# A change to a kernel

A Trainium2 kernel in raw Bass. Each change is traced through the code before it is run; then its result is given, and at the end why.

## The inputs

From the reference program:

~~~python
kernel_name = 'mk_conv_attn_hybrid_d2_conv_nchw512_r2_e72106'
~~~

The reference program's inputs, by name, type and shape:

~~~text
x: float32 [4, 256, 32, 32]
L0_conv_wq: float32 [32, 256]
L0_conv_bq: float32 [32]
L0_conv_wk: float32 [32, 256]
L0_conv_bk: float32 [32]
L0_conv_wv: float32 [256, 256]
L0_conv_bv: float32 [256]
L0_conv_gamma: float32 [1]
L1_attn_W1: float32 [256, 256]
L1_attn_W2: float32 [256, 256]
L1_attn_bias: float32 [256]
L1_ffn_expert_sel: float32 [32, 256]
L1_ffn_keys: float32 [32, 256, 64]
L1_ffn_values: float32 [32, 64, 256]
~~~

## The kernel

This version passes the check below. Parts that the changes do not touch are left out, as marked.

~~~python
import concourse.bass as bass
from concourse import mybir
from contextlib import ExitStack
import itertools
F32 = mybir.dt.float32
F32R = mybir.dt.float32r
BF16 = mybir.dt.bfloat16
I32 = mybir.dt.int32
U32 = mybir.dt.uint32
ALU = mybir.AluOpType
ACT = mybir.ActivationFunctionType
AX = mybir.AxisListType
P = 128
B, C, H, W = 4, 256, 32, 32
HW = H * W
N = B * HW
TB = HW // P
NT = N // P
CH = C // P
QK = C // 8
WT = P // H
KB = W // WT
REACH = 32
NE, HID = 32, 64
CAP = N + P
ROW = C + 2
ID, WEIGHT = C, C + 1
SLOT_TILES = 2 * N // P + NE
MIN_FULL = (2 * N - NE * (P - 1)) // P
GROUP = 4
NB = 4
BLK = 8
LN_EPS = 1e-5
PB = NE * (P // BLK) // P
PR = NE * BLK // P
PLAN_WARM = 8
FIRST_WARM = 13
WARM = 26
PADROW = 2 * N
S_AV, S_MIX, S_NORM2, S_ROUTE, S_POS = 1, 2, 3, 4, 5
LAST = S_POS
def attention_moe(nc, x_cm, x_tok, wqT, bq, wkT, bk, wvT, bv, gamma, w1, w2, bias, selT, keys, values, out):
    slots_d = nc.dram_tensor("slot_rows", [NE * CAP + P, ROW], F32, kind="Internal").ap()
    pair_d = nc.dram_tensor("expert_outputs", [2 * N, C], F32, kind="Internal").ap()
    with ExitStack() as ctx:
        def sb(name, shape, dt=F32):
            return ctx.enter_context(nc.sbuf_tensor(name, shape, dt))
        def ps(name, shape, dt=F32):
            return ctx.enter_context(nc.psum_tensor(name, shape, dt))
        def sem(name):
            return ctx.enter_context(nc.semaphore(name))
        wqk = sb("wqk", [P, CH, 2 * QK])
        bqk = sb("bqk", [2 * QK, 1])
        wv = sb("wv", [P, CH, C])
        gbv = sb("gbv", [P, C])
        gam = sb("gam", [P, 1])
        w12_hi = sb("w12_hi", [P, 2, CH, C], F32R)
        w12_lo = sb("w12_lo", [P, 2, CH, C], F32R)
        biasb = sb("biasb", [P, C])
        sels = sb("sels", [P, CH, NE])
        keys_s = sb("keys_s", [P, CH, NE, HID])
        values_s = sb("values_s", [HID, NE, C])
        ident = sb("ident", [P, P])
        band = sb("band", [P, P + REACH])
        upper = sb("upper", [P, P], BF16)
        ones_b = sb("ones_b", [P, P], BF16)
        ones_f = sb("ones_f", [P, 2 * NE])
        warm = sb("warm", [P, 512], BF16)
        iota_e2 = sb("iota_e2", [P, 2, NE])
        iota_e = iota_e2[:, 0, :]
        lbase = sb("lbase", [P, 2, NE])
        ebase = lbase[:, 0, :]
        iota_p = sb("iota_p", [P, 1])
        out_ids = sb("out_ids", [P, NT, 2], I32)
        pad_rows = sb("pad_rows", [P, BLK, ROW])
        half_neg = sb("half_neg", [P, 1])
        xc_or_xin = sb("xc_or_xin", [P, max(2 * CH * HW, NB * GROUP * ROW)])
        xc = xc_or_xin[:, 0:2 * CH * HW].rearrange("p (b a n) -> p b a n", b=2, a=CH)
        q_s = sb("q_s", [P, W, WT, H])
        k_s = sb("k_s", [P, 2, KB, W])
        vT = sb("vT", [P, 2, KB, C])
        xt = sb("xt", [P, 4, C])
        prob = sb("prob", [P, 2, KB * WT, W])
        gmax = sb("gmax", [P, 2, WT * KB])
        gsum = sb("gsum", [P, 2, WT * KB])
        ginv = sb("ginv", [P, 2, WT * KB])
        t1 = sb("t1", [P, 2, C])
        t1b = sb("t1b", [P, 2, C])
# ... lines 89 to 107 left out
        hot = sb("hot", [P, 2, 2, NE])
        hotb = sb("hotb", [P, 2, NE], BF16)
        seen = sb("seen", [P, NE], BF16)
        spot = sb("spot", [P, 2, NE])
        picked = sb("picked", [P, 2, 2, NE])
# ... lines 113 to 127 left out
        pick_r = sb("pick_r", [P, PR, NE])
        off_b = sb("off_b", [P, PB])
        off_r = sb("off_r", [P, PR])
        tmp_b = sb("tmp_b", [P, 2, PB, NE])
        tmp_r = sb("tmp_r", [P, 2, PR, NE])
        ends = sb("ends", [P, 4, NE])
        ebase_b = sb("ebase_b", [P, 2, NE])
        eoff_r = sb("eoff_r", [P, NE])
        pad_b = sb("pad_b", [P, 2, PB])
        pad_r = sb("pad_r", [P, 2, PR])
        over_b = sb("over_b", [P, PB])
        over_r = sb("over_r", [P, PR])
        pad_b_i = sb("pad_b_i", [P, PB], I32)
        pad_r_i = sb("pad_r_i", [P, PR], I32)
        sched = sb("sched", [P, 2])
        sums = sb("sums", [P, 2])
        i128 = sb("i128", [P, 1])
        used = sb("used", [P, 1])
        term = sb("term", [P, 2])
        junk = sb("junk", [P, 2, 2 * NE])
        sched_i = sb("sched_i", [1, 2, P], I32)
        xin = xc_or_xin[:, 0:NB * GROUP * ROW].rearrange("p (b k r) -> p b k r", b=NB, k=GROUP)
        dest = sb("dest", [P, NB, GROUP], I32)
        wgt = sb("wgt", [P, NB, GROUP])
        uT = prob.rearrange("p b j v -> p b (j v)")[:, 0].rearrange("p (k a n) -> p k a n", k=GROUP, a=CH)
        kk = q_s[:, W // 4:W // 2].rearrange("p w g h -> p (w g h)").rearrange(
            "p (b k a n) -> p b k a n", b=2, k=GROUP, a=CH)
        hT = q_s[0:HID, 0:W // 4].rearrange("p w g h -> p (w g h)").rearrange("p (b k n) -> p b k n", b=2, k=GROUP)
        yb = vT[:, :, :, :].rearrange("p a (b k) n -> p (a b) k n", k=GROUP)
        E = ps("E", [P, WT * KB * W])
        bank = {i: ps(f"bank{i}", [P, 512]) for i in range(2, 8)}
        av_p = bank[2][:, 0:C]
        mix_p = bank[3][:, :].rearrange("p (a s n) -> p a s n", a=CH, s=2)
        h_p = bank[4][:, 0:C]
        t2_p = bank[5][:, 0:C].rearrange("p (a n) -> p a n", a=CH)
        lg_p = bank[6][:, 0:NE]
        pos_p = bank[6][:, NE:2 * NE]
        first_qk_p = [E[:, c * 512:(c + 1) * 512] for c in range(2)]
        v_banks = [2, 3, 4, 5, 6, 7]
        cnt_p = bank[6][:, 0:NE]
        sched_p = bank[2][0:1, 0:2 * P]
        T_p = [E[:, q * 512:(q + 1) * 512].rearrange("p (k a n) -> p k a n", k=2, a=CH) for q in range(2)]
        H_p = [bank[2 + q][0:HID, 0:2 * P].rearrange("p (k n) -> p k n", k=2) for q in range(2)]
        Y_p = [bank[6 + q][:, :].rearrange("p (k n) -> p k n", k=2) for q in range(2)]
        ld_wproj, ld_wmix, ld_bcast, ld_keys = sem("ld_wproj"), sem("ld_wmix"), sem("ld_bcast"), sem("ld_keys")
        ld_xc = [sem(f"ld_xc{i}") for i in range(2)]
        ld_xt = [sem(f"ld_xt{i}") for i in range(4)]
        pick_step, q_zero, spare_done, warm_ready = sem("pick_step"), sem("q_zero"), sem("spare_done"), sem("warm_ready")
        const_raw, const_done, gbv_done = sem("const_raw"), sem("const_done"), sem("gbv_done")
        qk_mm, q_out, k_out, v_mm, v_out = sem("qk_mm"), sem("q_out"), sem("k_out"), sem("v_mm"), sem("v_out")
        e_mm, max_done, centred, exp_done = sem("e_mm"), sem("max_done"), sem("centred"), sem("exp_done")
        sum_done, inv_done, prob_done, av_mm = sem("sum_done"), sem("inv_done"), sem("prob_done"), sem("av_mm")
        t1_done, bn1_done, mv1_done, ve1_done = sem("t1_done"), sem("bn1_done"), sem("mv1_done"), sem("ve1_done")
        rstd1_done, u1_done, t1b_done = sem("rstd1_done"), sem("u1_done"), sem("t1b_done")
        w_hi_done, w_lo_done, uh_hi_done = sem("w_hi_done"), sem("w_lo_done"), sem("uh_hi_done")
        mix_mm, uh_out, h_mm, t2_done = sem("mix_mm"), sem("uh_out"), sem("h_mm"), sem("t2_done")
        bn2_done, mv2_done, ve2_done, rstd2_done = sem("bn2_done"), sem("mv2_done"), sem("ve2_done"), sem("rstd2_done")
        u2_done, u2_copied, u2T_mm, u2T_out = sem("u2_done"), sem("u2_copied"), sem("u2T_mm"), sem("u2T_out")
        lg_mm, ex_done, ex1_done, sig_done = sem("lg_mm"), sem("ex_done"), sem("ex1_done"), sem("sig_done")
        top_done, topi_done, topf_done, hot_done = sem("top_done"), sem("topi_done"), sem("topf_done"), sem("hot_done")
        hotb_done, pos_mm, seen_done, spot_done = sem("hotb_done"), sem("pos_mm"), sem("seen_done"), sem("spot_done")
        slotf_done, slot_done, cols_done = sem("slotf_done"), sem("slot_done"), sem("cols_done")
        scattered = [sem(f"scattered{i}") for i in range(4)]
        cnt_mm, plan, padr_done = sem("cnt_mm"), sem("plan"), sem("padr_done")
        sched_done, sched_mm, sched_out, pads_filled = sem("sched_done"), sem("sched_mm"), sem("sched_out"), sem("pads_filled")
        ld_rows = [sem(f"ld_rows{i}") for i in range(NB)]
        nmr1_done, nmr2_done, pads_done = sem("nmr1_done"), sem("nmr2_done"), sem("pads_done")
        cols_out, T_mm, T_out, H_mm, hid_out = sem("cols_out"), sem("T_mm"), sem("T_out"), sem("H_mm"), sem("hid_out")
        keys_out, Y_mm, y_out_a, y_out_v = sem("keys_out"), sem("Y_mm"), sem("y_out_a"), sem("y_out_v")
        y_sent = [sem(f"y_sent{i}") for i in range(NB)]
        ld_pair = [sem(f"ld_pair{i}") for i in range(NB * GROUP // 2)]
        half_sum, out_sum = sem("half_sum"), sem("out_sum")
        stored = sem("stored")
        def after(eng, s, n):
            if not isinstance(n, int) or n > 0:
                eng.wait_ge(s, n)
        def computed(eng, value):
            if isinstance(value, int):
                return value
            reg = eng.alloc_register(f"wait_value_{next(number)}")
            eng.reg_mov(reg, value)
            return eng.snap(reg)
        def loaded(eng, regs, words, largest):
            eng.reg_load(regs, words)
            return [eng.snap(r, min_val=0, max_val=largest) for r in regs]
        number = itertools.count()
        ITER = SLOT_TILES // (NB * GROUP)
        FIRST = MIN_FULL // (NB * GROUP)
        def over_groups(eng, step, between=None):
            for i in range(FIRST):
                for g in range(NB):
                    step(i, g, i == 0 and g == 0, False)
            if between:
                between()
            with eng.Fori(FIRST, ITER - 1) as i:
                for g in range(NB):
                    step(i, g, False, False)
            for g in range(NB):
                step(ITER - 1, g, False, g == NB - 1)
        def following(i, g):
            return (i, g + 1) if g < NB - 1 else (i + 1, 0)
        def pairs(i, g):
            return i * (2 * NB) + 2 * g
        def groups(i, g):
            return i * NB + g
        def dma_count(i):
            return i * (16 * GROUP)
        CG = 2
        CHUNKS = NT // CG
        DEPTH = NB * GROUP // CG
        pair_buf = [yb.rearrange("p b k n -> p (b k) n").rearrange("p (d t) n -> p d t n", t=CG),
                    xc_or_xin[:, 0:NB * GROUP * C].rearrange("p (d t n) -> p d t n", t=CG, n=C)]
        def proj_work(s):
            b, j = s // TB + 1, s % TB
            if b >= B:
                return None
            return b, j, ([j - (TB - 2)] if j >= TB - 2 else [])
        def qk_bank(b, c):
            return first_qk_p[c] if b == 0 else bank[7]
        def v_bank(b, j):
            return bank[v_banks[j % len(v_banks)]] if b == 0 else bank[7]
        def v_no(b, j):
            return b * KB + j
        block = ctx.enter_context(nc.Block())
        @block.sync
        def _(sp):
# ... lines 254 to 267 left out
            for t in range(NT):
# ... lines 269 to 273 left out
                sp.dma_start(xt[:, t % 4, :], x_tok[t * P:(t + 1) * P, :]).then_inc(ld_xt[t % 4], 16)
                b = t // TB + 2
                if t % TB == 4 and 2 <= b < B:
                    sp.wait_ge(v_mm, v_no(b - 2, KB - 1) + 1)
                    sp.wait_ge(qk_mm, 2 * (b - 1))
                    sp.dma_start(xc[:, b % 2, :, :],
                                 x_cm[:, b * HW:(b + 1) * HW].rearrange(half, p=P)).then_inc(ld_xc[b % 2], 16)
            sp.wait_ge(const_done, 1)
            sp.dma_start(slots_d[NE * CAP:NE * CAP + P, :], pad_rows[:, 0, :]).then_inc(spare_done, 16)
            sp.wait_ge(spare_done, 16)
# ... lines 284 to 287 left out
            def load_group(i, g, first, last):
                start = loaded(sp, starts, sched_i[0:1, 1, bass.ds(i * (NB * GROUP) + g * GROUP, GROUP)], NE * CAP)
                done = computed(sp, pairs(i, g) - 2 * NB + 2)
                sp.wait_ge(sched_out, 1)
                if not (isinstance(i, int) and i == 0):
                    sp.wait_ge(T_mm, done)
                    sp.wait_ge(cols_out, done)
                for k in range(GROUP):
                    sp.dma_start(xin[:, g, k, :], slots_d[bass.ds(start[k], P), :]).then_inc(ld_rows[g], 16)
# ... lines 297 to 307 left out
        def _(pool):
            g = nc.gpsimd
            g.memset(q_s[:, :, :, :], 0.0).then_inc(q_zero, 1)
            g.memset(ident[:, :], 0.0).then_inc(const_raw, 1)
            g.memset(upper[:, :], 1.0).then_inc(const_raw, 1)
            g.iota(band[:, :], pattern=[[1, P + REACH]], base=0, channel_multiplier=-1,
                   allow_small_or_imprecise_dtypes=True).then_inc(const_raw, 1)
            g.memset(pad_rows[:, :, :], 0.0).then_inc(const_raw, 1)
            g.memset(half_neg[:, :], -0.5)
            g.memset(ones_b[:, :], 1.0)
            g.memset(ones_f[:, :], 1.0)
            g.memset(seen[:, :], 0.0)
            g.iota(iota_e2[:, :, :], pattern=[[0, 2], [1, NE]], base=0, channel_multiplier=0, allow_small_or_imprecise_dtypes=True)
            g.iota(ebase[:, :], pattern=[[CAP, NE]], base=0, channel_multiplier=0, allow_small_or_imprecise_dtypes=True)
            g.iota(iota_p[:, :], pattern=[[0, 1]], base=0, channel_multiplier=1, allow_small_or_imprecise_dtypes=True)
            g.iota(i128[:, :], pattern=[[0, 1]], base=0, channel_multiplier=P, allow_small_or_imprecise_dtypes=True)
            for cols, pick, per in ((PB, pick_b, P // BLK), (PR, pick_r, BLK)):
                g.memset(pick[:, :, :], 1.0).then_inc(pick_step, 1)
# ... lines 326 to 332 left out
            g.iota(ebase_b[:, 0, :], pattern=[[CAP // BLK - P // BLK, NE]], base=0, channel_multiplier=0,
                   allow_small_or_imprecise_dtypes=True)
            g.iota(ebase_b[:, 1, :], pattern=[[CAP // BLK, NE]], base=0, channel_multiplier=0,
                   allow_small_or_imprecise_dtypes=True)
            g.iota(eoff_r[:, :], pattern=[[-BLK, NE]], base=0, channel_multiplier=0, allow_small_or_imprecise_dtypes=True)
            g.iota(off_b[:, :], pattern=[[P, PB]], base=0, channel_multiplier=1, allow_small_or_imprecise_dtypes=True)
            g.iota(off_r[:, :], pattern=[[P, PR]], base=0, channel_multiplier=1, allow_small_or_imprecise_dtypes=True)
            g.iota(out_ids[:, :, :], pattern=[[P, NT], [N, 2]], base=0, channel_multiplier=1).then_inc(const_raw, 1)
            pool.wait_ge(const_raw, 5)
# ... lines 342 to 350 left out
            g.affine_select(out=band[:, :], in_=band[:, :], compare_op=ALU.is_ge, fill=0.0, base=REACH,
                            pattern=[[-1, P + REACH]], channel_multiplier=1).then_inc(const_done, 1)
            def layer_norm_factors(t, mv, mv_done, rstd, used, ve_done, rstd_done, nmr_done):
                pool.wait_ge(mv_done, t + 1)
                after(pool, used, t - 1)
                g.tensor_scalar(rstd[:, t % 2, 0:1], mv[:, t % 2, 1:2], LN_EPS, None, ALU.add).then_inc(ve_done, 1)
                pool.wait_ge(ve_done, t + 1)
                g.tensor_tensor(rstd[:, t % 2, 1:2], rstd[:, t % 2, 0:1], half_neg[:, :], ALU.pow).then_inc(rstd_done, 1)
                pool.wait_ge(rstd_done, t + 1)
                g.tensor_scalar(rstd[:, t % 2, 2:3], mv[:, t % 2, 0:1], rstd[:, t % 2, 1:2], -1.0,
                                ALU.mult, ALU.mult).then_inc(nmr_done, 1)
            def scatter_rows(t, r):
                g.indirect_dma_start(
                    out=slots_d, out_offset=bass.IndirectOffsetOnAxis(ap=slot[:, t % 4, r:r + 1], axis=0),
                    in_=rows[:, t % 4, r, :], in_offset=None).then_inc(scattered[t % 4], 16)
            for s in range(NT + LAST + 1):
# ... lines 367 to 385 left out
                if t < NT:
                    pool.wait_ge(inv_done, t + 1)
                    g.tensor_tensor(prob[:, t % 2], prob[:, t % 2],
                                    ginv[:, t % 2].unsqueeze(2).to_broadcast([P, WT * KB, W]),
                                    ALU.mult).then_inc(prob_done, 1)
                t = s - S_POS
# ... lines 392 to 398 left out
            def fill_block(c):
                g.indirect_dma_start(
                    out=blocks_d, out_offset=bass.IndirectOffsetOnAxis(ap=pad_b_i[:, c:c + 1], axis=0),
                    in_=pad_rows[:, :, :].rearrange("p k c -> p (k c)"), in_offset=None,
                    bounds_check=NE * CAP // BLK - 1, oob_is_err=False).then_inc(pads_done, 16)
            def fill_row(c):
                g.indirect_dma_start(
                    out=slots_d, out_offset=bass.IndirectOffsetOnAxis(ap=pad_r_i[:, c:c + 1], axis=0),
                    in_=pad_rows[:, 0, :], in_offset=None,
                    bounds_check=NE * CAP - 1, oob_is_err=False).then_inc(pads_done, 16)
            fills = [(fill_block, c) for c in range(PB)] + [(fill_row, c) for c in range(PR)]
            def send_group(i, gr):
                copied = computed(pool, pairs(i, gr) + 2)
                for k in range(GROUP):
                    weighted = computed(pool, pairs(i, gr) + (k % 2 + 1))
                    pool.wait_ge(sched_out, 1)
                    pool.wait_ge(cols_out, copied)
                    pool.wait_ge(y_out_a if k < 2 else y_out_v, weighted)
                    g.indirect_dma_start(
                        out=pair_d, out_offset=bass.IndirectOffsetOnAxis(ap=dest[:, gr, k:k + 1], axis=0),
                        in_=yb[:, gr, k, :], in_offset=None,
                        bounds_check=2 * N - 1, oob_is_err=False).then_inc(y_sent[gr], 16)
            def pool_group(i, gr, first, last):
                send_group(i, gr)
                if isinstance(i, int) and i == 0:
                    for fill, c in fills[2 * gr:2 * gr + 2]:
                        fill(c)
# ... lines 426 to 428 left out
        def _(act):
            a = nc.scalar
            def q_evac(b, c):
                act.wait_ge(qk_mm, 2 * b + c + 1)
                after(act, e_mm, TB * (b - 1) + (c + 1) * TB // 2)
                if b == 0:
                    act.wait_ge(q_zero, 1)
                for g in range(WT):
                    qa = a.activation(q_s[g * QK:(g + 1) * QK, c * W // 2:(c + 1) * W // 2, g, :],
                                      qk_bank(b, c)[0:QK, :].rearrange("p (w h) -> p w h", h=H), ACT.Identity,
                                      bias=bqk[0:QK, 0:1])
                qa.then_inc(q_out, 1)
            for c in range(2):
                q_evac(0, c)
            act.wait_ge(ld_wmix, 48)
            a.activation(w12_hi[:, :, :, :], w12[:, :, :, :], ACT.Copy).then_inc(w_hi_done, 1)
            for s in range(NT + LAST):
# ... lines 446 to 451 left out
                if t < NT:
                    act.wait_ge(centred, t + 1)
                    a.activation(prob[:, t % 2], prob[:, t % 2], ACT.Exp).then_inc(exp_done, 1)
                t = s - S_NORM2
# ... lines 456 to 480 left out
            def transposed(i, g):
                for q in range(2):
                    act.wait_ge(T_mm, pairs(i, g) + (q + 1))
                    after(act, H_mm, pairs(i, g))
                    a.activation(uT[:, 2 * q:2 * q + 2], T_p[q], ACT.Copy).then_inc(T_out, 1)
            def weighted(i, g):
                after(act, y_sent[g], dma_count(i))
                act.wait_ge(cols_out, pairs(i, g) + 2)
                act.wait_ge(Y_mm, pairs(i, g) + 1)
                for k in range(2):
                    a.activation(yb[:, g, k, :], Y_p[0][:, k, :], ACT.Copy, scale=wgt[:, g, k:k + 1]).then_inc(y_out_a, 1)
            experts = [act.alloc_register(f"keys_expert{k}") for k in range(GROUP)]
            def keys_copied(i, g):
                expert = loaded(act, experts, sched_i[0:1, 0, bass.ds(i * (NB * GROUP) + g * GROUP, GROUP)], NE - 1)
                after(act, H_mm, pairs(i, g) - 2 if g >= 2 or not (isinstance(i, int) and i == 0) else 0)
                for k in range(GROUP):
                    done = a.activation(kk[:, g % 2, k], keys_s[:, :, bass.ds(expert[k], 1), :].rearrange(
                        "p a e n -> p a (e n)"), ACT.Copy)
                done.then_inc(keys_out, 1)
            def act_group(i, g, first, last):
                if not last:
                    keys_copied(*following(i, g))
                    transposed(*following(i, g))
                weighted(i, g)
            act.wait_ge(sched_out, 1)
            act.wait_ge(ld_keys, 32)
            keys_copied(0, 0)
            transposed(0, 0)
            over_groups(act, act_group)
            for c in range(CHUNKS):
                act.wait_ge(out_sum, c + 1)
                rows_out = out[c * CG * P:(c + 1) * CG * P, :].rearrange("(t p) n -> p t n", p=P)
                act.dma_start(rows_out, t2[:, c * CG:(c + 1) * CG]).then_inc(stored, 16)
            act.wait_ge(stored, 16 * CHUNKS)
        @block.vector
        def _(dve):
            v = nc.vector
            def k_evac(b, c):
                dve.wait_ge(qk_mm, 2 * b + c + 1)
                after(dve, e_mm, TB * (b - 1))
                for g in range(WT):
                    src = qk_bank(b, c)[QK:2 * QK, :].rearrange("p (v j g) -> p g j v", g=WT, j=KB)[:, g]
                    ka = v.tensor_scalar(k_s[g * QK:(g + 1) * QK, b % 2, :, c * W // 2:(c + 1) * W // 2], src,
                                         bqk[QK:2 * QK, 0:1], None, ALU.add)
                ka.then_inc(k_out, 1)
            def v_evac(b, j):
                dve.wait_ge(v_mm, v_no(b, j) + 1)
                after(dve, av_mm, TB * (b - 1))
                v.scalar_tensor_tensor(out=vT[:, b % 2, j, :], in0=v_bank(b, j)[:, 0:C], scalar=gam[:, 0:1], in1=gbv[:, :],
                                       op0=ALU.mult, op1=ALU.add).then_inc(v_out, 1)
            v.memset(warm[:, :], 0.0).then_inc(warm_ready, 1)
            dve.wait_ge(ld_bcast, 48)
            v.tensor_scalar(gbv[:, :], gbv[:, :], gam[:, 0:1], None, ALU.mult).then_inc(gbv_done, 1)
            dve.wait_ge(ld_wproj, 16 * 5)
            for c in range(2):
                k_evac(0, c)
            dve.wait_ge(gbv_done, 1)
            for j in range(KB):
                v_evac(0, j)
            dve.wait_ge(const_done, 1)
            for s in range(NT + LAST):
                t, t1_, tm, t2_, tr, tp = s, s - S_AV, s - S_MIX, s - S_NORM2, s - S_ROUTE, s - S_POS
                soft, res1, res2 = t < NT, 0 <= t1_ < NT, 0 <= t2_ < NT
                route, place = 0 <= tr < NT, 0 <= tp < NT
                work = proj_work(s)
                if res2:
                    dve.wait_ge(h_mm, t2_ + 1)
                    dve.wait_ge(t1b_done, t2_ + 1)
                    v.tensor_tensor(t2[:, t2_], h_p, t1b[:, t2_ % 2], ALU.add).then_inc(t2_done, 1)
                if soft:
                    dve.wait_ge(e_mm, t + 1)
                    v.tensor_reduce(gmax[:, t % 2], E[:, :].rearrange("p (a v) -> p a v", v=W),
                                    AX.X, ALU.max).then_inc(max_done, 1)
                if res2:
                    dve.wait_ge(t2_done, t2_ + 1)
                    v.bn_stats(bn2[:, t2_ % 2], t2[:, t2_]).then_inc(bn2_done, 1)
                if soft:
                    dve.wait_ge(max_done, t + 1)
                    after(dve, av_mm, t - 1)
                    v.tensor_tensor(prob[:, t % 2].rearrange("p (j w) v -> p w j v", w=WT),
                                    E[:, :].rearrange("p (w j v) -> p w j v", w=WT, v=W),
                                    gmax[:, t % 2].rearrange("p (w j) -> p w j", w=WT).unsqueeze(3)
                                    .to_broadcast([P, WT, KB, W]), ALU.subtract).then_inc(centred, 1)
                if res2:
                    dve.wait_ge(bn2_done, t2_ + 1)
                    after(dve, nmr2_done, t2_ - 1)
                    v.bn_aggr(mv2[:, t2_ % 2], bn2[:, t2_ % 2]).then_inc(mv2_done, 1)
                if route:
                    dve.wait_ge(ex_done, tr + 1)
                    v.tensor_scalar(ex1[:, tr % 2], ex[:, tr % 2], 1.0, None, ALU.add).then_inc(ex1_done, 1)
                if place:
                    dve.wait_ge(pos_mm, tp + 1)
                    v.tensor_tensor(spot[:, tp % 2], pos_p, ebase[:, :], ALU.add).then_inc(spot_done, 1)
                if route:
                    dve.wait_ge(ex1_done, tr + 1)
                    v.reciprocal(sig[:, tr % 2], ex1[:, tr % 2]).then_inc(sig_done, 1)
                if place:
                    dve.wait_ge(spot_done, tp + 1)
                    v.tensor_tensor_reduce(picked[:, tp % 2, 0], hot[:, tp % 2, 0], spot[:, tp % 2], 1.0, 0.0,
                                           ALU.mult, ALU.add, slotf[:, tp % 2, 0:1]).then_inc(slotf_done, 1)
                if route:
                    dve.wait_ge(sig_done, tr + 1)
                    after(dve, cols_done, 2 * (tr - 1))
                    v.max(top[:, tr % 2], sig[:, tr % 2]).then_inc(top_done, 1)
                if place:
                    v.tensor_tensor_reduce(picked[:, tp % 2, 1], hot[:, tp % 2, 1], spot[:, tp % 2], 1.0, 0.0,
                                           ALU.mult, ALU.add, slotf[:, tp % 2, 1:2]).then_inc(slotf_done, 1)
                if route:
                    dve.wait_ge(top_done, tr + 1)
                    v.max_index(topi[:, tr % 2], top[:, tr % 2], sig[:, tr % 2]).then_inc(topi_done, 1)
                if place:
                    v.tensor_tensor(seen[:, :], seen[:, :], hotb[:, tp % 2], ALU.add).then_inc(seen_done, 1)
                if 0 <= tm < NT:
                    dve.wait_ge(uh_hi_done, tm + 1)
                    v.tensor_tensor(uh_lo[:, tm % 2], mix_p, uh_hi[:, tm % 2].bitcast(F32), ALU.subtract).then_inc(uh_out, 1)
                if s == 1:
                    dve.wait_ge(w_hi_done, 1)
                    v.tensor_tensor(w12_lo[:, :, :, :], w12[:, :, :, :], w12_hi[:, :, :, :].bitcast(F32),
                                    ALU.subtract).then_inc(w_lo_done, 1)
                if soft:
                    dve.wait_ge(exp_done, t + 1)
                    v.tensor_reduce(gsum[:, t % 2], prob[:, t % 2], AX.X, ALU.add).then_inc(sum_done, 1)
                if route:
                    dve.wait_ge(topi_done, tr + 1)
                    v.tensor_copy(topf[:, tr % 2], topi[:, tr % 2, 0:2]).then_inc(topf_done, 1)
                if place:
                    dve.wait_ge(slotf_done, 2 * tp + 2)
                    after(dve, scattered[tp % 4], 32 * (tp // 4))
                    v.tensor_copy(slot[:, tp % 4], slotf[:, tp % 2]).then_inc(slot_done, 1)
                if soft:
                    dve.wait_ge(sum_done, t + 1)
                    after(dve, prob_done, t - 1)
                    v.reciprocal(ginv[:, t % 2], gsum[:, t % 2]).then_inc(inv_done, 1)
                if route:
                    dve.wait_ge(topf_done, tr + 1)
                    for r in range(2):
                        v.tensor_scalar(hot[:, tr % 2, r], iota_e[:, :], topf[:, tr % 2, r:r + 1], None,
                                        ALU.is_equal).then_inc(hot_done, 1)
                if work:
                    for c in work[2]:
                        k_evac(work[0], c)
                    if not work[2]:
                        v_evac(work[0], work[1])
                if route:
                    dve.wait_ge(hot_done, 2 * tr + 2)
                    after(dve, pos_mm, tr - 1)
                    v.tensor_tensor(hotb[:, tr % 2], hot[:, tr % 2, 0], hot[:, tr % 2, 1], ALU.add).then_inc(hotb_done, 1)
                if res1:
                    dve.wait_ge(av_mm, t1_ + 1)
                    dve.wait_ge(ld_xt[t1_ % 4], 16 * (t1_ // 4 + 1))
# ... lines 631 to 637 left out
                    v.bn_aggr(mv1[:, t1_ % 2], bn1[:, t1_ % 2]).then_inc(mv1_done, 1)
                if work and work[2]:
                    v_evac(work[0], work[1])
            dve.wait_ge(cnt_mm, 1)
            v.tensor_scalar(full_i[:, :], cnt_p, 1.0 / P, -(P - 1) / (2 * P), ALU.mult, ALU.add).then_inc(plan, 1)
            v.tensor_scalar(tiles_i[:, :], cnt_p, 1.0 / P, (P - 1) / (2 * P), ALU.mult, ALU.add).then_inc(plan, 1)
            v.tensor_scalar(blk_i[:, :], cnt_p, 1.0 / BLK, (BLK - 1) / (2 * BLK), ALU.mult, ALU.add).then_inc(plan, 1)
            v.tensor_tensor(padr[:, :], cnt_p, ebase[:, :], ALU.add).then_inc(plan, 1)
            dve.wait_ge(plan, 4)
            v.tensor_copy(lists[:, 0, :], full_i[:, :]).then_inc(plan, 1)
# ... lines 648 to 711 left out
            def hidden(i, g):
                for q in range(2):
                    dve.wait_ge(H_mm, pairs(i, g) + (q + 1))
                    if g >= 2 or not (isinstance(i, int) and i == 0):
                        dve.wait_ge(Y_mm, pairs(i, g) - 2)
                    v.tensor_scalar(hT[:, g % 2, 2 * q:2 * q + 2, :], H_p[q], 0.0, None, ALU.max).then_inc(hid_out, 1)
            def columns(i, g):
                dve.wait_ge(ld_rows[g], dma_count(i) + 16 * GROUP)
                after(dve, y_sent[g], dma_count(i))
                v.tensor_copy(dest[:, g, :], xin[:, g, :, ID].bitcast(I32)).then_inc(cols_out, 1)
                v.tensor_copy(wgt[:, g, :], xin[:, g, :, WEIGHT]).then_inc(cols_out, 1)
            def weighted(i, g):
                after(dve, y_sent[g], dma_count(i))
                dve.wait_ge(cols_out, pairs(i, g) + 2)
                dve.wait_ge(Y_mm, pairs(i, g) + 2)
                for k in range(2, GROUP):
                    v.tensor_scalar(yb[:, g, k, :], Y_p[1][:, k - 2, :], wgt[:, g, k:k + 1], None, ALU.mult).then_inc(y_out_v, 1)
            def dve_group(i, g, first, last):
                hidden(i, g)
                columns(i, g)
                weighted(i, g)
            over_groups(dve, dve_group)
            for c in range(CHUNKS):
                dve.wait_ge(ld_pair[c % DEPTH], 32 * (c // DEPTH + 1))
                t2c = t2[:, c * CG:(c + 1) * CG]
                v.tensor_tensor(t2c, t2c, pair_buf[0][:, c % DEPTH], ALU.add).then_inc(half_sum, 1)
                dve.wait_ge(half_sum, c + 1)
                v.tensor_tensor(t2c, t2c, pair_buf[1][:, c % DEPTH], ALU.add).then_inc(out_sum, 1)
        @block.tensor
        def _(pe):
            m = nc.tensor
            def qk_proj(b, c):
                if b > 0:
                    pe.wait_ge(v_out, v_evacs[0])
                    pe.wait_ge(k_out, 2 * b + c)
                    pe.wait_ge(q_out, 2 * b + c)
                for a in range(CH):
                    mm = m.matmul(qk_bank(b, c)[0:2 * QK, :], wqk[:, a, :], xc[:, b % 2, a, c * 512:(c + 1) * 512],
                                  start=(a == 0), stop=(a == CH - 1))
                mm.then_inc(qk_mm, 1)
                qk_evacs[0] += 1
            def v_proj(b, j):
                if b == 0:
                    after(pe, v_out, max(0, j + 1 - len(v_banks)))
                else:
                    pe.wait_ge(v_out, v_evacs[0])
                    pe.wait_ge(k_out, qk_evacs[0])
                    pe.wait_ge(q_out, qk_evacs[0])
                for a in range(CH):
                    mm = m.matmul(v_bank(b, j)[:, 0:C], xc[:, b % 2, a, j * P:(j + 1) * P], wv[:, a, :],
                                  start=(a == 0), stop=(a == CH - 1))
                mm.then_inc(v_mm, 1)
                v_evacs[0] += 1
            v_evacs, qk_evacs = [0], [0]
            pe.wait_ge(warm_ready, 1)
            for _ in range(FIRST_WARM):
                m.matmul(bank[7][:, :], warm[:, 0:P], warm[:, :], start=True, stop=True)
            pe.wait_ge(ld_wproj, 16 * 5)
            pe.wait_ge(ld_xc[0], 16)
            for c in range(2):
                qk_proj(0, c)
            for j in range(KB):
                v_proj(0, j)
            pe.wait_ge(const_done, 1)
            pe.wait_ge(ld_wmix, 48)
            for s in range(NT + LAST):
                t = s
                if t < NT:
                    b, tb = t // TB, t % TB
                    after(pe, centred, t)
                    pe.wait_ge(q_out, max(2 * b + 1 + tb // (TB // 2), 2))
                    pe.wait_ge(k_out, 2 * (b + 1))
                    for w in range(WT):
                        mm = m.matmul(E[:, w * KB * W:(w + 1) * KB * W],
                                      q_s[:, WT * tb + w].rearrange("p g h -> p (g h)"),
                                      k_s[:, b % 2].rearrange("p j v -> p (j v)"), start=True, stop=True)
                    mm.then_inc(e_mm, 1)
                work = proj_work(s)
                if work:
                    b, j, chunks = work
                    if j == 0:
                        pe.wait_ge(ld_xc[b % 2], 16 * (b // 2 + 1))
                    for c in chunks:
                        qk_proj(b, c)
                    if not chunks:
                        v_proj(b, j)
                t = s - S_POS
                if 0 <= t:
                    pe.wait_ge(hotb_done, t + 1)
                    after(pe, seen_done, t)
                    after(pe, spot_done, t)
                    pe.wait_ge(ex_done, min(t + 2, NT))
                    m.matmul(pos_p, upper[:, :], hotb[:, t % 2], start=True, stop=False)
                    m.matmul(pos_p, ones_b[:, :], seen[:, :], start=False, stop=True).then_inc(pos_mm, 1)
                t = s - S_MIX
                if 0 <= t < NT:
                    pe.wait_ge(u1_done, t + 1)
                    after(pe, uh_out, t)
                    tail = t % TB > 0
                    for a in range(CH):
                        cs = slice(a * P, (a + 1) * P)
                        m.transpose(mix_p[:, a, 0, :], u1[:, t % 3, cs], ident[:, :])
                        mm = m.matmul(mix_p[:, a, 1, :], u1[:, t % 3, cs], band[:, 0:P], start=True, stop=not tail)
                        if tail:
                            mm = m.matmul(mix_p[:, a, 1, 0:REACH], u1[P - REACH:P, (t - 1) % 3, cs],
                                          band[P - REACH:P, P:P + REACH], start=False, stop=True)
                    mm.then_inc(mix_mm, 1)
                t = s - S_AV
                if 0 <= t < NT:
                    b = t // TB
                    pe.wait_ge(prob_done, t + 1)
                    pe.wait_ge(v_out, (b + 1) * KB)
                    after(pe, t1_done, t)
                    pr = prob[:, t % 2].rearrange("p (j w) v -> p j (w v)", w=WT)
                    for j in range(KB):
                        mm = m.matmul(av_p, pr[:, j, :], vT[:, b % 2, j, :], start=(j == 0), stop=(j == KB - 1))
                    mm.then_inc(av_mm, 1)
                t = s - S_NORM2
                if 0 <= t < NT:
                    pe.wait_ge(u2_done, t + 1)
                    after(pe, u2T_out, t)
                    for a in range(CH):
                        mm = m.transpose(t2_p[:, a, :], rows[:, t % 4, 0, a * P:(a + 1) * P], ident[:, :])
                    mm.then_inc(u2T_mm, 1)
                t = s - S_MIX
                if 0 <= t < NT:
                    pe.wait_ge(uh_out, t + 1)
                    after(pe, t2_done, t)
                    pe.wait_ge(w_lo_done, 1)
                    splits = [(uh_hi, w12_hi), (uh_hi, w12_lo), (uh_lo, w12_hi)]
                    terms = [(u, w, side, a) for side in range(2) for a in range(CH) for u, w in splits]
                    for i, (u, w, side, a) in enumerate(terms):
                        mm = m.matmul(h_p, u[:, t % 2, a, side, :], w[:, side, a, :],
                                      start=(i == 0), stop=(i == len(terms) - 1))
                    mm.then_inc(h_mm, 1)
                t = s - S_NORM2
                if 0 <= t < NT:
                    pe.wait_ge(u2T_out, t + 1)
                    after(pe, ex_done, t)
                    after(pe, spot_done, t - 1)
                    for a in range(CH):
                        mm = m.matmul(lg_p, u2T[:, t % 2, a, :], sels[:, a, :], start=(a == 0), stop=(a == CH - 1))
                    mm.then_inc(lg_mm, 1)
                if work and work[2]:
                    v_proj(work[0], work[1])
            pe.wait_ge(seen_done, NT)
            m.matmul(cnt_p, ones_b[:, :], seen[:, :], start=True, stop=True).then_inc(cnt_mm, 1)
            for _ in range(PLAN_WARM):
                m.matmul(bank[7][:, :], ones_b[:, :], warm[:, :], start=True, stop=True)
            pe.wait_ge(sched_done, 2)
            for c in range(2):
                mm = m.matmul(sched_p[:, c * P:(c + 1) * P], sched[:, c:c + 1], ident[:, :], start=True, stop=True)
            mm.then_inc(sched_mm, 1)
            pe.wait_ge(sched_out, 1)
            pe.wait_ge(ld_keys, 32)
            for _ in range(WARM):
                m.matmul(bank[7][:, :], ones_b[:, :], warm[:, :], start=True, stop=True)
            def transpose_pair(i, g, q):
                if q == 0:
                    pe.wait_ge(ld_rows[g], dma_count(i) + 16 * GROUP)
                    after(pe, T_out, pairs(i, g))
                for k in (2 * q, 2 * q + 1):
                    for a in range(CH):
                        mm = m.transpose(T_p[q][:, k % 2, a, :], xin[:, g, k, a * P:(a + 1) * P], ident[:, :])
                mm.then_inc(T_mm, 1)
            def hidden_pair(i, g, q):
                if q == 0:
                    after(pe, hid_out, pairs(i, g))
                pe.wait_ge(T_out, pairs(i, g) + (q + 1))
                for k in (2 * q, 2 * q + 1):
                    for a in range(CH):
                        mm = m.matmul(H_p[q][:, k % 2, :], kk[:, g % 2, k, a, :], uT[:, k, a, :],
                                      start=(a == 0), stop=(a == CH - 1))
                mm.then_inc(H_mm, 1)
            def output_pair(i, g, q, expert):
                after(pe, (y_out_a, y_out_v)[q], pairs(i, g))
                pe.wait_ge(hid_out, pairs(i, g) + (q + 1))
                for k in (2 * q, 2 * q + 1):
                    mm = m.matmul(Y_p[q][:, k % 2, :], hT[:, g % 2, k, :], values_s[:, bass.ds(expert[k], 1), :],
                                  start=True, stop=True)
                mm.then_inc(Y_mm, 1)
            experts = [pe.alloc_register(f"expert{k}") for k in range(GROUP)]
            def pe_group(i, g, first, last):
                expert = loaded(pe, experts, sched_i[0:1, 0, bass.ds(i * (NB * GROUP) + g * GROUP, GROUP)], NE - 1)
                pe.wait_ge(keys_out, groups(i, g) + 1)
                for q in range(2):
                    hidden_pair(i, g, q)
                if not last:
                    for q in range(2):
                        transpose_pair(*following(i, g), q)
                for q in range(2):
                    output_pair(i, g, q, expert)
# ... lines 904 to 906 left out
def kernel(**inputs):
# ... lines 908 to 929 left out
    laid = {k: np.ascontiguousarray(v) for k, v in laid.items()}
    nc = bacc.Bacc("TRN2", target_bir_lowering=False, num_devices=1)
    args = [nc.dram_tensor(k, v.shape, mybir.dt.from_np(v.dtype), kind="ExternalInput").ap() for k, v in laid.items()]
    args.append(nc.dram_tensor("out", [N, C], F32, kind="ExternalOutput").ap())
# ... lines 934 to 938 left out
~~~

## The check

Each version is built for the chip and then run in the instruction-level simulator with its race detector on. The run must end, and the outputs must be finite and agree with the reference within bounds. A version can fail by a data race, a semaphore race, a deadlock, NaN or inf, wrong values, a read of memory that it has not written, or a refusal by the build. The simulator fills memory that was never written with NaN and refuses most reads of bytes that still belong to an earlier tile.

## Change 1, to the kernel above

~~~diff
--- before.py
+++ after.py
@@ -33,6 +33,7 @@
 LN_EPS = 1e-5
 PB = NE * (P // BLK) // P
 PR = NE * BLK // P
+DRAIN_WARM = 6
 PLAN_WARM = 8
 FIRST_WARM = 13
 WARM = 26
@@ -164,7 +165,8 @@
         pos_p = bank[6][:, NE:2 * NE]
         first_qk_p = [E[:, c * 512:(c + 1) * 512] for c in range(2)]
         v_banks = [2, 3, 4, 5, 6, 7]
-        cnt_p = bank[6][:, 0:NE]
+        EARLY_V = 5
+        cnt_p = bank[3][:, 0:NE]
         sched_p = bank[2][0:1, 0:2 * P]
         T_p = [E[:, q * 512:(q + 1) * 512].rearrange("p (k a n) -> p k a n", k=2, a=CH) for q in range(2)]
         H_p = [bank[2 + q][0:HID, 0:2 * P].rearrange("p (k n) -> p k n", k=2) for q in range(2)]
@@ -535,9 +537,8 @@
             for c in range(2):
                 k_evac(0, c)
             dve.wait_ge(gbv_done, 1)
-            for j in range(KB):
+            for j in range(EARLY_V):
                 v_evac(0, j)
-            dve.wait_ge(const_done, 1)
             for s in range(NT + LAST):
                 t, t1_, tm, t2_, tr, tp = s, s - S_AV, s - S_MIX, s - S_NORM2, s - S_ROUTE, s - S_POS
                 soft, res1, res2 = t < NT, 0 <= t1_ < NT, 0 <= t2_ < NT
@@ -561,6 +562,10 @@
                                     E[:, :].rearrange("p (w j v) -> p w j v", w=WT, v=W),
                                     gmax[:, t % 2].rearrange("p (w j) -> p w j", w=WT).unsqueeze(3)
                                     .to_broadcast([P, WT, KB, W]), ALU.subtract).then_inc(centred, 1)
+                if s == 0:
+                    for j in range(EARLY_V, KB):
+                        v_evac(0, j)
+                    dve.wait_ge(const_done, 1)
                 if res2:
                     dve.wait_ge(bn2_done, t2_ + 1)
                     after(dve, nmr2_done, t2_ - 1)
@@ -588,7 +593,7 @@
                 if route:
                     dve.wait_ge(top_done, tr + 1)
                     v.max_index(topi[:, tr % 2], top[:, tr % 2], sig[:, tr % 2]).then_inc(topi_done, 1)
-                if place:
+                if place and tp < NT - 1:
                     v.tensor_tensor(seen[:, :], seen[:, :], hotb[:, tp % 2], ALU.add).then_inc(seen_done, 1)
                 if 0 <= tm < NT:
                     dve.wait_ge(uh_hi_done, tm + 1)
@@ -770,22 +775,26 @@
             pe.wait_ge(ld_xc[0], 16)
             for c in range(2):
                 qk_proj(0, c)
-            for j in range(KB):
+            for j in range(EARLY_V):
+                v_proj(0, j)
+            def energies(t):
+                b, tb = t // TB, t % TB
+                after(pe, centred, t)
+                pe.wait_ge(q_out, max(2 * b + 1 + tb // (TB // 2), 2))
+                pe.wait_ge(k_out, 2 * (b + 1))
+                for w in range(WT):
+                    mm = m.matmul(E[:, w * KB * W:(w + 1) * KB * W],
+                                  q_s[:, WT * tb + w].rearrange("p g h -> p (g h)"),
+                                  k_s[:, b % 2].rearrange("p j v -> p (j v)"), start=True, stop=True)
+                mm.then_inc(e_mm, 1)
+            energies(0)
+            for j in range(EARLY_V, KB):
                 v_proj(0, j)
             pe.wait_ge(const_done, 1)
             pe.wait_ge(ld_wmix, 48)
             for s in range(NT + LAST):
-                t = s
-                if t < NT:
-                    b, tb = t // TB, t % TB
-                    after(pe, centred, t)
-                    pe.wait_ge(q_out, max(2 * b + 1 + tb // (TB // 2), 2))
-                    pe.wait_ge(k_out, 2 * (b + 1))
-                    for w in range(WT):
-                        mm = m.matmul(E[:, w * KB * W:(w + 1) * KB * W],
-                                      q_s[:, WT * tb + w].rearrange("p g h -> p (g h)"),
-                                      k_s[:, b % 2].rearrange("p j v -> p (j v)"), start=True, stop=True)
-                    mm.then_inc(e_mm, 1)
+                if 0 < s < NT:
+                    energies(s)
                 work = proj_work(s)
                 if work:
                     b, j, chunks = work
@@ -803,6 +812,9 @@
                     pe.wait_ge(ex_done, min(t + 2, NT))
                     m.matmul(pos_p, upper[:, :], hotb[:, t % 2], start=True, stop=False)
                     m.matmul(pos_p, ones_b[:, :], seen[:, :], start=False, stop=True).then_inc(pos_mm, 1)
+                    if t == NT - 1:
+                        m.matmul(cnt_p, ones_b[:, :], hotb[:, t % 2], start=True, stop=False)
+                        m.matmul(cnt_p, ones_b[:, :], seen[:, :], start=False, stop=True).then_inc(cnt_mm, 1)
                 t = s - S_MIX
                 if 0 <= t < NT:
                     pe.wait_ge(u1_done, t + 1)
@@ -816,6 +828,9 @@
                             mm = m.matmul(mix_p[:, a, 1, 0:REACH], u1[P - REACH:P, (t - 1) % 3, cs],
                                           band[P - REACH:P, P:P + REACH], start=False, stop=True)
                     mm.then_inc(mix_mm, 1)
+                if s > NT:
+                    for _ in range(DRAIN_WARM):
+                        m.matmul(bank[7][:, :], ones_b[:, :], warm[:, :], start=True, stop=True)
                 t = s - S_AV
                 if 0 <= t < NT:
                     b = t // TB
@@ -854,8 +869,6 @@
                     mm.then_inc(lg_mm, 1)
                 if work and work[2]:
                     v_proj(work[0], work[1])
-            pe.wait_ge(seen_done, NT)
-            m.matmul(cnt_p, ones_b[:, :], seen[:, :], start=True, stop=True).then_inc(cnt_mm, 1)
             for _ in range(PLAN_WARM):
                 m.matmul(bank[7][:, :], ones_b[:, :], warm[:, :], start=True, stop=True)
             pe.wait_ge(sched_done, 2)
~~~

### Trace

1. The hunks in order.
   - `DRAIN_WARM = 6` is a new constant.
   - `EARLY_V = 5` is new, and `cnt_p` moves from `bank[6]` to `bank[3][:, 0:NE]`.
   - Vector prologue: `v_evac(0, j)` runs for j 0..4 only, and the `const_done` wait leaves. Both the remaining evacuations 5..7 and that wait come back inside s == 0, after `centred`.
   - The `seen` add is skipped for tp = 31.
   - Tensor prologue: v_proj 0..4, then `energies(0)` on E, then v_proj 5..7. The loop calls `energies(s)` for 0 < s < 32.
   - At t = 31 the count becomes two matmuls on `hotb` and `seen`, and the old count with its `seen_done` wait of NT goes.
   - Six warm matmuls to bank 7 run for each s > 32.

2. Constants: NT = 32, TB = 8, KB = 8, WT = 4, LAST = 5. The s loops on Vector and Tensor run 0..36. E holds 4·8·32 = 1024 fp32 per partition, two banks, and it also holds `first_qk_p`.

3. Can `energies(0)` overwrite E while the first q/k projections are still being read? It waits `q_out` at max(0+1+0, 2) = 2 and `k_out` at 2. Scalar's `q_evac(0,0)` and `q_evac(0,1)` each increment `q_out` on their last activation, and Vector's two `k_evac` calls do the same for `k_out`. Both readers of both E banks are therefore finished before the write.

4. `energies(0)` now precedes `pe.wait_ge(const_done, 1)`. Does it read anything that only that wait covered? Its operands are `q_s` and `k_s`. The zero blocks of `q_s` come from Pool's memset, which increments `q_zero`. Scalar does `act.wait_ge(q_zero, 1)` before its first write, so `q_out` at 2 comes after the memset. `k_s` for b = 0 is covered by `k_out`. No constant is read.

5. The early value projections use banks 2..6 for j = 0..4, with `after(pe, v_out, 0)` skipped. j = 5 goes to `v_banks[5]` = 7, earlier used only by Tensor's own warm matmuls. j = 6 goes to bank 2 after `v_out` 1, and j = 7 to bank 3 after `v_out` 2. Those two increments come from v_evac(0,0) and v_evac(0,1), which Vector issues before its loop. No bank is overwritten while it is being read.

6. Is there a cycle of waits? Vector: k_evacs, v_evac 0..4, then at s = 0 `e_mm` 1, the reduction, `max_done` 1, the subtraction, and v_evac 5..7 on `v_mm` 6..8. Tensor: v_proj 0..4, `energies(0)` needing only `q_out` and `k_out`, then v_proj 5..7 needing at most `v_out` 2. Nothing that Tensor does before v_proj 7 needs the late evacuations.

   Next, s = 0 on Tensor has `proj_work(0)` = (1, 0, []), and `v_proj(1,0)` waits `v_out` at 8, `k_out` at 2, `q_out` at 2. `v_evacs[0]` is 8 by then, the same number as before. Vector reaches 8 inside s = 0 without needing v_proj(1,0); its own v_evac(1,0) stands later in that trip and waits `v_mm` 9. The waits close.

7. Does Vector touch a constant before the moved `const_done` wait? At s = 0, `res2`, `route` and `place` are false. What runs is the max reduction on E, the subtraction into `prob` and the v_evacs, which use `gam` and `gbv`, covered by `ld_bcast` and `gbv_done`. `iota_e` and `ebase` are first read at s = 4 and s = 5, after the wait.

8. Later uses of banks 2..7: `av_p` at s = 1 and `mix_p` at s = 2 are written by Tensor after it waited `v_out` 8 at s = 0, so every first-image v bank has been drained. For a middle trip, s = 9: `energies(9)` has b = 1, tb = 1 and waits `centred` 9, `q_out` 3, `k_out` 4, unchanged. `e_mm` still gets one increment per tile, 32 in all, so `q_evac` and `k_evac` thresholds keep their meaning.

9. `seen` now gets 31 increments, tp = 0..30. Who waits for more? Tensor's `after(pe, seen_done, t)` has its largest t = 31, at s = 36, and is met by the add for tp = 30 in Vector's s = 35. The only printed wait for 32 is removed. Lines 367 to 385 of Pool and 446 to 480 of Scalar are left out.

10. Is the count right? At t = 31, `seen` holds hotb 0..30, and `hotb[:, 1]` holds tile 31 after `hotb_done` 32. The products `ones_b` × `hotb` and `ones_b` × `seen` sum over partitions to the total over all 32 tiles, equal to the old value. Per-partition counts are at most 32, exact in BF16. The group is `start=True, stop=False`, then `start=False, stop=True`, adjacent in the same columns, so the first clears the bank's written bits and the second accumulates, as the Trainium skill describes in PSUM – Partial Sum Buffer.

11. Can anything write `seen` or `hotb` under these reads? The tp = 31 add is gone, so `seen` has no further printed writer. `hotb[:, 1]` was last written at tr = 31, s = 35. Without the skip, Vector's add after `pos_mm` 32 would race with the count matmul; the condition `tp < NT - 1` closes that.

12. Bank conflicts around `cnt_p`: right after `pos_mm` 32 Vector reads `pos_p` in bank 6, while the count goes to bank 3, another bank. Is bank 3 free? The last `mix_p` write is t = 31 at s = 33; in that trip Tensor waits `uh_out` 32 before the h matmuls. Vector's `uh_lo` read precedes `uh_out` and itself waits `uh_hi_done`, so the hi conversion is finished too. At s = 36 nothing reads bank 3.

13. Vector then reads `cnt_p` after `cnt_mm` 1, with its four `plan` ops. Tensor meanwhile writes bank 7 in PLAN_WARM, and `sched_p` in bank 2 after `sched_done` 2. `H_p[1]` reuses bank 3 only after Tensor's `sched_out` wait. The scheduling body 648 to 711 is left out, but `sched` is computed from the counts, so its results follow those reads.

14. DRAIN_WARM at s = 33..36 writes bank 7. Who read it last? Projections stop at s = 23. `energies(28)` onward waits `q_out` 8 and `k_out` 8, and the AV step at s = 32 waits `v_out` 32. All evacuations precede s = 33. The next reader is `Y_p[1]`, after fresh `start=True` matmuls. `ones_b` and `warm` are set before `const_done` and `warm_ready`, both waited. The added matmuls stand between the mix group at s = 33 and the h group, in other banks, so they cut into no accumulation.

15. Names: `EARLY_V` sits in the enclosing function and both blocks see it; `energies` is defined before its call; the removed `t = s` has no use before `t = s - S_POS`. Matmul operand types (BF16 by BF16, 32 columns) are legal.

16. No fault has been found. The riskiest new access is the count read of `seen` and `hotb` beside Vector's last placement step, closed by `if place and tp < NT - 1:` with the move to bank 3. The next riskiest is `energies(0)` ahead of `const_done`, closed by the `q_out` and `k_out` waits. The forecast is that this version passes, with residual doubt only over lines left out.

Verdict before the run: it passes the check (chance of passing: 92 in 100).

### Result

The version passed the check.

## Why change 1 passed

A near version failed with a data race:

~~~text
RaceCondition: Single-core race (core 0)
WRITE(seen) without proper synchronization with prior op READ(seen) which is PE instruction #1257, but this WRITE is only synchronized with PE instructions through #1255.
Prior Instruction I-7955 :  PE Matmult out=[dt.float32@bank3_set:[[512, 128], [1, 32]]] in=[dt.bfloat16@seen_set:[[32, 128], [1, 32]], dt.bfloat16@ones_b_set:[[128, 128], [1, 128]]] start_tensor_calc=False stop_tensor_calc=True tile_size=(128, 128) tile_position=(0, 0)  update:S[cnt_mm]++1
[cut]
~~~

From that version to this one:

~~~diff
--- before.py
+++ after.py
@@ -594,5 +594,5 @@
                     dve.wait_ge(top_done, tr + 1)
                     v.max_index(topi[:, tr % 2], top[:, tr % 2], sig[:, tr % 2]).then_inc(topi_done, 1)
-                if place:
+                if place and tp < NT - 1:
                     v.tensor_tensor(seen[:, :], seen[:, :], hotb[:, tp % 2], ALU.add).then_inc(seen_done, 1)
                 if 0 <= tm < NT:
~~~

The easiest place to break is the last placement trip, s = 36. Tensor there issues four matmuls in a row: two into `pos_p`, the second with `.then_inc(pos_mm, 1)`, then two into `cnt_p`, the second reading `seen` with `.then_inc(cnt_mm, 1)`. Vector is released by `dve.wait_ge(pos_mm, tp + 1)`, which covers the position pair only. Nothing makes its `seen` add wait for the count pair.

The line that keeps this right is `if place and tp < NT - 1:`. It drops the add for tp = 31, so no printed write of `seen` follows those reads. The total survives because tile 31 enters through `hotb[:, t % 2]`; `seen` holds tiles 0 to 30.

The near version has `if place:`. Its message names a write of `seen` against PE instruction #1257, a matmul into `bank3_set` that updates `cnt_mm`: the second count matmul. Vector is ordered only through #1255, likely the second position matmul, the one that increments `pos_mm`.

In the kernel before the change, `pe.wait_ge(seen_done, NT)` put the count read after the last add. The rule is that a wait orders only work up to the increment it sees; code and message both give it.

On a chip. No chip run of this version is shown, and a pass in the simulator leaves that open.

The trace in hindsight. The forecast was right. Step 11 decided it: it said that without the skip "Vector's add after `pos_mm` 32 would race with the count matmul", which is the pair in the near version's message. Step 10 showed why the skipped add loses nothing from the count.

No step on which the forecast rests is false. Step 9 only gives its line range loosely: of Scalar's 446 to 480, lines 452 to 455 are printed, and they do not touch `seen_done`. The 31 increments of `seen_done`, the `v_out` thresholds 1, 2 and 8, the waits at s = 9 and the last projection at s = 23 all recount.

Steps 9 and 13 touched left-out lines (367 to 385, 446 to 451, 456 to 480, 648 to 711). For the simulator, the pass settles whether those lines wait for a 32nd `seen_done` increment or break the scheduling that follows the count.

To carry over. When a read of an accumulator is moved behind an earlier increment on the same engine, check whether the next writer waits for that read or only for the earlier increment; if a last update is dropped to avoid the race, check that its term enters the sum another way.
